# A change to a kernel

A Trainium2 kernel in raw Bass. Each change is traced through the code before it is run; then its result is given, and at the end why.

## The inputs

The reference program's inputs, by name, type and shape:

~~~text
L0_attn_x: float32 [8, 1024, 128]
L0_attn_W_disp: float32 [128, 256]
L0_attn_W_val: float32 [128, 128]
L0_attn_rel_pos_emb: float32 [64, 16]
L0_attn_W_strain: float32 [16, 16]
L0_attn_W_pos: float32 [16, 16]
L0_attn_W_bond: float32 [16, 1]
L0_attn_W_dmg: float32 [16, 16]
L0_attn_b_dmg: float32 [16]
L0_attn_W_dmg_out: float32 [16, 1]
L0_attn_b_dmg_out: float32 [1]
L0_attn_W_cproj: float32 [128, 128]
L0_ffn_router_w: float32 [160, 128]
L0_ffn_expert_bias: float32 [160]
L0_ffn_w_gate: float32 [160, 64, 128]
L0_ffn_w_down: float32 [160, 128, 64]
L0_ffn_w_gate_shared: float32 [64, 128]
L0_ffn_w_down_shared: float32 [128, 64]
~~~

## The kernel

This version passes the check below. Parts that the changes do not touch are left out, as marked.

~~~python
from collections import namedtuple
from contextlib import ExitStack
import concourse.bass as bass
from concourse import mybir
F32 = mybir.dt.float32
BF16 = mybir.dt.bfloat16
I32 = mybir.dt.int32
U32 = mybir.dt.uint32
ALU = mybir.AluOpType
ACT = mybir.ActivationFunctionType
AX = mybir.AxisListType
P = 128
NEG = -1.0e30
LN_EPS = 1e-5
GATE_EPS = 1e-9
ROUTED_SCALE = 2.5
FAR = -1.0e9
TOPK = 8
POOL_ITEMS = (3,)
Programs = namedtuple("Programs", "sync gpsimd scalar vector tensor")
BIASED = (6, 14)
def moe_attention_layer(nc, x, w_dispT, w_val, relT, w_strain, w_pos, w_bond, w_dmg, b_dmg,
                        w_dmg_out, b_dmg_out, w_cproj, router_wT, expert_bias, w_expert,
                        w_gate_sharedT, w_down_sharedT, out):
    B, T, C = x.shape
    D, E = relT.shape[1], relT.shape[0]
    H = w_dispT.shape[0] // E
    HS = C // H
    NE = router_wT.shape[1]
    I = w_gate_sharedT.shape[1]
    HG = 2
    HH = H // HG
    TC = 512
    CB = T // TC
    NCH = B * CB
    J = TC // P
    NBLK = NCH * J
    NTOK = B * T
    PAD = D
    SW = TC + PAD
    NTILE = NTOK * TOPK // P + NE
    NSLOT = NTILE * P
    TB = 4
    NBATCH = NTILE // TB
    ZR = NSLOT // NCH // P
    BUF = 8
    BANDW = P * HH
    HALF = P // 2
    assert C == P and HH * E == P and D == HALF and NTILE % (BUF * TB) == 0
    with ExitStack() as ctx:
        def dram(name, shape, dt=F32):
            return nc.dram_tensor(name, shape, dt).ap()
        def sem(name):
            return ctx.enter_context(nc.semaphore(name))
# ... lines 55 to 65 left out
        def chunk_rows(t, it):
            return t[bass.ds(it * TC, TC), :].rearrange("(j p) c -> p j c", p=P)
        held = sem("held")
        def some(n):
            return not isinstance(n, int) or n > 0
        def peeled(e, n, body):
            body(0)
            with e.Fori(1, n) as i:
                body(i)
        def ahead(e, n, body):
            body(0)
            with e.Fori(1, n - 1) as i:
                body(i)
            body(n - 1, last=True)
        def sb(name, shape, dt=F32, c=ctx):
            return c.enter_context(nc.sbuf_tensor(name, shape, dt))
        ident = sb("ident", [P, P])
        gates_all = sb("gates_all", [P, NBLK * TOPK])
        slots_all = sb("slots_all", [P, NBLK * TOPK])
# ... lines 85 to 106 left out
        with ExitStack() as c:
# ... lines 108 to 116 left out
            psw = c.enter_context(nc.psum_tensor("psw", [P, 5, 512], F32))
# ... lines 118 to 124 left out
            with nc.Block() as block:
# ... lines 126 to 147 left out
                def _(pool):
# ... lines 149 to 153 left out
                    pool.affine_select(out=bm[:], in_=bm[:], compare_op=ALU.is_ge, fill=0.0, base=E - 1,
                                       pattern=[[E, HH]], channel_multiplier=-1).then_inc(blockmask_ready, 1)
                    pool.memset(ident[:], 0.0).then_inc(pool_step, 1)
                    pool.memset(mask_sb[:], 0.0).then_inc(pool_step, 1)
                    pool.memset(tri[:], 1.0)
# ... lines 159 to 161 left out
                    pool.affine_select(out=mask_sb[:], in_=mask_sb[:], compare_op=ALU.is_ge, fill=NEG,
                                       base=-(D - 1), pattern=[[1, D]], channel_multiplier=1).then_inc(pool_step, 1)
                    pool.affine_select(out=ident[:], in_=ident[:], compare_op=ALU.not_equal, fill=1.0, base=0,
                                       pattern=[[-1, P]], channel_multiplier=1)
                    pool.affine_select(out=tri[:], in_=tri[:], compare_op=ALU.is_gt, fill=0.0, base=0,
# ... lines 167 to 193 left out
                def _(pe):
                    pe.wait_ge(loaded, 16 * 15)
                    for ty in range(2):
                        pe.wait_ge(bd_ready, ty + 1)
                        for g in range(HG):
                            pe.matmul(psw[:, ty * HG + g, 0:P], wdT[:, g, :], bd[:, ty, :], start=True, stop=True)
                    pe.matmul(psw[:, 4, 0:D], wpos_sb[:], rel_sb[:], start=True, stop=True).then_inc(w1_done, 1)
        with ExitStack() as c:
# ... lines 202 to 224 left out
            ps_t = c.enter_context(nc.psum_tensor("ps_t", [P, TC], F32))
            ps_s = c.enter_context(nc.psum_tensor("ps_s", [P, 2, TC], F32))
            ps_v = c.enter_context(nc.psum_tensor("ps_v", [P, J, C], F32))
            ps_r = c.enter_context(nc.psum_tensor("ps_r", [P, 2, 512], F32))
            ps_h = c.enter_context(nc.psum_tensor("ps_h", [P, TC], F32))
            ps_y = c.enter_context(nc.psum_tensor("ps_y", [P, J, C], F32))
# ... lines 231 to 243 left out
            STEPS = 3 * J + 10
            def rank_ps(j):
                return ps_r[:, j // 2, (j % 2) * NE:(j % 2 + 1) * NE]
            with nc.Block() as block:
                @block.sync
                def _(sp):
                    def load(it, u):
                        sp.dma_start(xin[:, u], chunk_rows(x_rows, it)).then_inc(x_loaded[u], 16)
# ... lines 252 to 276 left out
                    def root(it):
                        pool.wait_ge(var_ready, it + 1)
                        pool.tensor_tensor(rstd[:], ve[:], mhalf[:], ALU.pow).then_inc(rstd_ready, 1)
# ... lines 280 to 302 left out
                    def copy_turned(it):
                        act.wait_ge(xt_done, it + 1)
                        act.activation(xT[:], ps_t[:], ACT.Copy).then_inc(xt_copied, 1)
# ... lines 306 to 325 left out
                def _(pe):
                    def turn(it):
                        if some(it):
                            pe.wait_ge(xt_copied, it)
                        for j in range(J):
                            pe.wait_ge(xn_ready, J * it + j + 1)
                            t = pe.transpose(ps_t[:, j * P:(j + 1) * P], xn[:, j, :], ident[:])
                        t.then_inc(xt_done, 1)
                    def body(it, last=False):
# ... lines 335 to 373 left out
                    def stats(it, loads, u):
                        if some(16 * loads):
                            dve.wait_ge(x_loaded[u], 16 * loads)
                        for j in range(J):
                            dve.bn_stats(st6[:, j, :], xin[:, u, j, :]).then_inc(stats_ready, 1)
                        dve.wait_ge(stats_ready, 2 * J * it + J)
                        dve.sem_inc(held, 1)
                        for j in range(J):
                            dve.bn_aggr(mv[:, j, :], st6[:, j, :]).then_inc(stats_ready, 1)
                        dve.wait_ge(stats_ready, 2 * J * it + 2 * J)
                        dve.tensor_scalar(ve[:], mv[:, :, 1], LN_EPS, None, ALU.add).then_inc(var_ready, 1)
                    def norm(it, u):
                        dve.wait_ge(rstd_ready, it + 1)
                        if some(16 * it):
                            dve.wait_ge(stored["xn"], 16 * it)
                        if some(it):
                            dve.wait_ge(xt_done, it)
                        for j in range(J):
                            dve.tensor_scalar(xn[:, j, :], xin[:, u, j, :], mv[:, j, 0:1], rstd[:, j:j + 1],
                                              ALU.subtract, ALU.mult).then_inc(xn_ready, 1)
# ... lines 394 to 482 left out
                    def then(ins):
                        nonlocal n
                        n += 1
                        ins.then_inc(place_step, 1)
                        if some(n):
                            dve.wait_ge(place_step, n)
# ... lines 489 to 507 left out
                def _(sp):
                    sp.wait_ge(tiles_known, 1)
                    sp.dma_start(tile_expert_dram.rearrange("o (g p) -> p (o g)", p=P), tei[:], allow_slow_non_contiguous=True)\
                        .then_inc(te_stored, 16)
        NS = J * TOPK
        with ExitStack() as c:
            slot_moved, slot_sorted = sem("slot_moved"), sem("slot_sorted")
            with nc.Block() as block:
                @block.sync
                def _(sp):
                    sp.wait_ge(te_stored, 16)
                @block.vector
                def _(dve):
                    def move(it):
                        ranks = ranks_all[:, it * J:(it + 1) * J, :]
                        dve.tensor_tensor(ranks, ranks, carry[:].unsqueeze(1).to_broadcast([P, J, NE]), ALU.add)\
                            .then_inc(slot_moved, 1)
                    move(0)
                    for it in range(NCH):
                        if it + 1 < NCH:
                            move(it + 1)
                        dve.wait_ge(slot_moved, it + 1)
                        for j in range(it * J, (it + 1) * J):
                            last = dve.max(slots_all[:, j * TOPK:(j + 1) * TOPK], ranks_all[:, j, :])
                        last.then_inc(slot_sorted, 1)
                    dve.wait_ge(slot_sorted, NCH)
        routing.close()
        start.close()
        NI = 16
        CH = 4
        NSTEP = 2 * NCH
        win_loaded = [sem(f"win_loaded{g}") for g in range(HG)]
        sub_dve, sub_pool, gelu_done, item_done = sem("sub_dve"), sem("sub_pool"), sem("gelu_done"), sem("item_done")
        tanh_done, logits_in = sem("tanh_done"), sem("logits_in")
        turned, tokens_in, max_in, exped = sem("turned"), sem("tokens_in"), sem("max_in"), sem("exped")
        o_scale, o_scaled, o_turned = sem("o_scale"), sem("o_scaled"), sem("o_turned")
        band_out, band_in, band_turned, band_copied = sem("band_out"), sem("band_in"), sem("band_turned"), sem("band_copied")
        av_done, v_loaded, v_spread = sem("av_done"), sem("v_loaded"), sem("v_spread")
        mask_loaded, part_loaded = sem("mask_loaded"), sem("part_loaded")
        o_copied, cproj_done, y_copied = sem("o_copied"), sem("cproj_done"), sem("y_copied")
        y_ready, y_stored = sem("y_ready"), sem("y_stored")
        v_zeroed = sem("v_zeroed")
        here_done = sem("here_done")
        rows_in, slots_here = sem("rows_in"), sem("slots_here")
        scattered = [sem(f"scattered{u}") for u in range(2)]
        gates_here, base_in = sem("gates_here"), sem("base_in")
        gathered = [sem(f"gathered{j}") for j in range(J)]
        weighed, routed_summed, acc_added = sem("weighed"), sem("routed_summed"), sem("acc_added")
        routed_stored = sem("routed_stored")
        te_in = sem("te_in")
        rows_loaded = [sem(f"rows_loaded{u}") for u in range(BUF)]
        experts_loaded = [sem(f"experts_loaded{u}") for u in range(BUF)]
        experts_loaded_pool = [sem(f"experts_loaded_pool{u}") for u in range(BUF)]
        ys_stored = [sem(f"ys_stored{u}") for u in range(BUF)]
        rows_turned, rows_copied, up_done = sem("rows_turned"), sem("rows_copied"), sem("up_done")
        gate_done, hidden_done, down_done = sem("gate_done"), sem("hidden_done"), sem("down_done")
        ys_ready = sem("ys_ready")
        u_dve = sb("u_dve", [P, 4, 8, TC])
        u_pool = sb("u_pool", [P, 2, 8, TC])
        s_win = sb("s_win", [P, HG, 2, SW])
        tanh_sb = sb("tanh_sb", [P, 2, TC])
        lg = sb("lg", [P, 2, CH, TC])
        ml = sb("ml", [P, J, D, HH])
        mx = sb("mx", [P, J, HH])
        oinv = sb("oinv", [P, J, HH])
        o_sb = sb("o_sb", [P, J, C])
        band = sb("band", [P, J, BANDW])
        at_sb = sb("at_sb", [P, 2, 4, P])
        v_raw = sb("v_raw", [P, 2 * J, C])
        v_one = sb("v_one", [P, 2 * J, H, HS + 1])
        mask_t = sb("mask_t", [P, D])
        oT_sb = sb("oT_sb", [P, TC])
        part_t = sb("part_t", [P, J, C])
        y_sb = sb("y_sb", [P, J, C])
        slot_now = sb("slot_now", [P, 2, NS], U32)
        xr = sb("xr", [P, 2, J, C])
        yg = sb("yg", [P, NS, C])
        gate_now = sb("gate_now", [P, 2, NS])
        acc = sb("acc", [P, 2, J, C])
        te_sb = sb("te_sb", [1, 6 * P], I32)
        self_gelu = sb("self_gelu", [P, 2])
        self_ready = sem("self_ready")
        ps_4 = ctx.enter_context(nc.psum_tensor("ps_4", [P, 4, TC], F32))
        ps_here = ctx.enter_context(nc.psum_tensor("ps_here", [P, 2, TC], F32))
        ps_2 = ctx.enter_context(nc.psum_tensor("ps_2", [P, 2, TC], F32))
        ps_l, ps_d = ps_4[:, 0:2], ps_4[:, 2]
        ps_acc = ps_4[:, 3].rearrange("p (j c) -> p j c", j=J)
        ps_u = ps_2[:, 0]
        ps_o = ps_2[:, 1, 0:J * HH * (HS + 1)].rearrange("p (j h e) -> p j h e", j=J, h=HH)
        def attention(half):
            first, end = half * NSTEP // 2, (half + 1) * NSTEP // 2
            it0 = first // 2
            biased = ((), BIASED)[half]
            chunk0 = (1 - half) * NCH // 2 - it0
            on_pool = POOL_ITEMS
            NP = len(on_pool)
            dve_of = [sum(q % 4 not in on_pool for q in range(n + 1)) for n in range(NI)]
            pool_of = [n + 1 - dve_of[n] for n in range(NI)]
            ND, NPI = dve_of[-1], pool_of[-1]
            def steps(e, step):
                for s, st in enumerate((("i", "ies", "iesa", "iesat"), ("isa", "iesaty", "iesat", "iesaty"))[half], first):
                    step(s, s // 2, s % 2, st)
                with e.Fori(it0 + 2, it0 + NCH // 2 - 1) as it:
                    for par in range(2):
                        step(it * 2 + par, it, par, ("iesat", "iesaty")[par])
                for s, st in enumerate((("iesat", "iesaty", "et"), ("iesat", "iesaty", "esat", "aty", "t", "y"))[half],
                                       end - 2):
                    step(s, s // 2, s % 2, st)
            def offsets(n):
                return n // 4, 16 * (n // 4) + 8 * (n % 4 // 2), n % 2
            def distances(n):
                return 7 if n >= 14 else 8
            def windows(par, ty, d0, nd):
                row = s_win[:, par, ty, d0 + 1:d0 + 1 + TC]
                return bass.AP(row.tensor, row.offset, [list(row.ap[0]), [1, nd], [1, TC]])
            def item_buffer(n):
                if n % 4 in on_pool:
                    return u_pool[:, (pool_of[n] - 1) % 2]
                return u_dve[:, (dve_of[n] - 1) % 4]
            def buffer_free(n):
                if n % 4 in on_pool:
                    return n + 1 - 8 // NP
                return max(m for m in range(-NI, n) if m % 4 not in on_pool
                           and (m // NI * ND + dve_of[m % NI]) == dve_of[n] - 4) + 1
            def sync(sp):
                def load_windows(b, tc, it, par):
                    if some(it):
                        if some(ND * (2 * it + par - 1)):
                            sp.wait_ge(sub_dve, ND * (2 * it + par - 1))
                            sp.sem_inc(held, 1)
                        if some(NPI * (2 * it + par - 1)):
                            sp.wait_ge(sub_pool, NPI * (2 * it + par - 1))
                            sp.sem_inc(held, 1)
                    for ty in range(2):
                        sp.dma_start(s_win[:, par, ty, :],
                                     s_dram[ty * HG + par, bass.ds(b, 1), :, bass.ds(tc * TC, SW)]
                                     .rearrange("b p t -> p (b t)")).then_inc(win_loaded[par], 16)
                def load_chunk(b, tc, it):
                    if some(4 * it):
                        sp.wait_ge(turned, 8 * it)
                    sp.dma_start(mask_t[:], mask_dram[bass.ds(tc, 1)].rearrange("n p d -> p (n d)"))\
                        .then_inc(mask_loaded, 16)
                    if some(it):
                        sp.wait_ge(v_spread, it)
                    for w in range(2 * J):
                        sp.dma_start(v_raw[:, w, :],
                                     val_dram[bass.ds(b, 1), bass.ds(tc * TC + w * HALF + 1, P), :]
                                     .rearrange("b p c -> p (b c)")).then_inc(v_loaded, 16)
                def band_trip(u):
                    sp.wait_ge(exped, u + 1)
                    sp.sem_inc(held, 1)
                    if some(16 * u):
                        sp.wait_ge(band_in, 16 * u)
                        sp.sem_inc(held, 1)
                    for h in range(2):
                        first = band_dram[0, :, h * HALF:(h + 1) * HALF, :]
                        skewed = bass.AP(first.tensor, first.offset,
                                         [[BANDW + HH, HALF], [P * BANDW, J], [1, D * HH]])
                        sp.dma_start(skewed, ml[h * HALF:(h + 1) * HALF].rearrange("p j d h -> p j (d h)"))\
                            .then_inc(band_out, 16)
                    sp.wait_ge(band_out, 32 * u + 32)
                    sp.sem_inc(held, 1)
# ... lines 670 to 672 left out
                def late(it):
                    return it >= NCH // 2 if isinstance(it, int) else half == 1
                def rows_of(it):
                    if late(it):
                        return chunk_rows(out_rows, it - NCH // 2)
                    return chunk_rows(part_dram, it + NCH // 2)
                def load_part(it):
                    if some(16 * it):
                        sp.wait_ge(y_stored, 16 * it)
                        sp.sem_inc(held, 1)
                    if late(it):
                        if some(16 * (it - it0 + 1)):
                            sp.wait_ge(routed_stored, 16 * (it - it0 + 1))
                            sp.sem_inc(held, 1)
                    sp.dma_start(part_t[:], rows_of(it))\
                        .then_inc(part_loaded, 16)
                def store_y(it):
                    sp.wait_ge(y_ready, it + 1)
                    sp.sem_inc(held, 1)
                    sp.dma_start(rows_of(it), y_sb[:]).then_inc(y_stored, 16)
                def load_rows(it, par):
                    s = 2 * it + par
                    if some(16 * NS * it):
                        sp.wait_ge(scattered[par], 16 * NS * it)
                        sp.sem_inc(held, 1)
                    if some(16 * s):
                        sp.wait_ge(rows_in, 16 * s)
                        sp.sem_inc(held, 1)
                    sp.dma_start(xr[:, par], chunk_rows(xn_dram, s)).then_inc(rows_in, 16)
                def store_routed(t, par):
                    if some(2 * (t - 1)):
                        sp.wait_ge(acc_added, 2 * (t - 1))
                        sp.sem_inc(held, 1)
                    if some(16 * (t - 2)):
                        sp.wait_ge(routed_stored, 16 * (t - 2))
                        sp.sem_inc(held, 1)
                    sp.dma_start(chunk_rows(out_rows, t - 2), acc[:, par]).then_inc(routed_stored, 16)
                def load_base(t, par):
                    if some(16 * (t - 2) if some(t - 2) else 0):
                        sp.wait_ge(routed_stored, 16 * (t - 2) if some(t - 2) else 0)
                        sp.sem_inc(held, 1)
                    if some(16 * (t - 1)):
                        sp.wait_ge(base_in, 16 * (t - 1))
                        sp.sem_inc(held, 1)
                    sp.dma_start(acc[:, 1 - par], chunk_rows(part_dram, t - 1)).then_inc(base_in, 16)
                def routed(it, par):
                    if half == 0:
                        if not late(it):
                            load_rows(it, par)
                        return
                    t = 2 * it + par - first
                    if some(t - 1):
                        store_routed(t, par)
                    if some(t):
                        load_base(t, par)
# ... lines 728 to 748 left out
                if half == 0:
                    chunk(0, 0, NCH // 2, rest=False)
                    for u in range(2):
                        sp.wait_ge(scattered[u], 16 * NS * (NCH // 2))
                    return
                store_routed(NCH, 0)
                load_base(NCH, 0)
                band_trip(end - 2)
                band_trip(end - 1)
                store_routed(NCH + 1, 1)
                sp.wait_ge(routed_stored, 16 * NCH)
                for it in (NCH - 2, NCH - 1):
                    load_part(it)
                    store_y(it)
                sp.wait_ge(y_stored, 16 * NCH)
            def gpsimd(pool):
                if half == 0:
                    pool.memset(v_one[:], 1.0).then_inc(v_zeroed, 1)
                    pool.wait_ge(v_zeroed, 1)
                def spread(it):
                    pool.wait_ge(v_loaded, 16 * 2 * J * (it + 1))
                    if some(16 * it):
                        pool.wait_ge(av_done, 16 * it)
                        pool.sem_inc(held, 1)
                    pool.tensor_copy(v_one[:, :, :, 0:HS], v_raw[:].rearrange("p w (h e) -> p w h e", h=H))\
                        .then_inc(v_spread, 1)
                def route(s, par, j):
                    pool.wait_ge(slots_here, s + 1)
                    pool.sem_inc(held, 1)
                    if half == 0:
                        pool.wait_ge(rows_in, 16 * (s + 1))
                        pool.sem_inc(held, 1)
                        for i in range(j * TOPK, (j + 1) * TOPK):
                            pool.indirect_dma_start(
                                xslot_dram, bass.IndirectOffsetOnAxis(ap=slot_now[:, par, i:i + 1], axis=0),
                                xr[:, par, j, :], None).then_inc(scattered[par], 16)
                    else:
                        if some(s - first):
                            pool.wait_ge(routed_summed, 2 * (s - first - 1) + j // 2 + 1)
                            pool.sem_inc(held, 1)
                        for i in range(j * TOPK, (j + 1) * TOPK):
                            pool.indirect_dma_start(
                                yg[:, i, :], None, yslot_dram,
                                bass.IndirectOffsetOnAxis(ap=slot_now[:, par, i:i + 1], axis=0)).then_inc(gathered[j], 16)
                def step(s, it, par, st):
                    for n in range(NI):
                        cgrp, d0, ty = offsets(n)
                        if "i" in st and n % 4 in on_pool:
                            if pool_of[n] == 1:
                                pool.wait_ge(win_loaded[par], 32 * it + 32)
                            if some(NI * s + buffer_free(n)):
                                pool.wait_ge(item_done, NI * s + buffer_free(n))
                            pool.tensor_tensor(
                                item_buffer(n)[:, 0:distances(n)], windows(par, ty, d0, distances(n)),
                                s_win[:, par, ty, PAD:PAD + TC].unsqueeze(1).to_broadcast([P, distances(n), TC]),
                                ALU.subtract).then_inc(sub_pool, 1)
                        if "y" in st and n == 12:
                            if some(it - 1):
                                pool.wait_ge(y_copied, it - 1)
                            if some(16 * (it - 1)):
                                pool.wait_ge(part_loaded, 16 * (it - 1))
                            pool.tensor_tensor(y_sb[:], y_sb[:], part_t[:], ALU.add).then_inc(y_ready, 1)
                        if "i" in st and n % 4 == 3:
                            route(s, par, n // 4)
                        if "a" in st and n == 7 and par == 0:
                            spread(it - 1)
                steps(pool, step)
            def scalar(act):
                def bring(s, it, par):
                    if half == 0:
                        if some(16 * NS * it):
                            act.wait_ge(scattered[par], 16 * NS * it)
                            act.sem_inc(held, 1)
                    else:
                        if some(2 * (s - first - 1)):
                            act.wait_ge(weighed, 2 * (s - first - 1))
                            act.sem_inc(held, 1)
                    act.activation(slot_now[:, par], slots_all[:, bass.ds((s - first) * NS, NS)], ACT.Copy)\
                        .then_inc(slots_here, 1)
                def gates(s, par):
                    if some(2 * (s - first - 1)):
                        act.wait_ge(weighed, 2 * (s - first - 1))
                    act.activation(gate_now[:, par], gates_all[:, bass.ds((s - first) * NS, NS)], ACT.Copy)\
                        .then_inc(gates_here, 1)
                def step(s, it, par, st):
                    for n in range(NI):
                        cgrp, d0, ty = offsets(n)
                        if "i" in st and n == 0 and isinstance(s, int) and s == first:
                            bring(s, it, par)
                        if half == 1 and "i" in st and n == 6:
                            gates(s, par)
                        if n % 4 == 1 and ("i" in st if n > 1 else "e" in st):
                            k = 4 * s + cgrp - 1
                            act.wait_ge(item_done, 4 * k + 4)
                            if some(k - 1):
                                act.wait_ge(logits_in, k - 1)
                            act.activation(tanh_sb[:, (cgrp - 1) % 2], ps_d[:], ACT.Tanh,
                                           bias=hbout[:], scale=0.5).then_inc(tanh_done, 1)
                        if "i" in st:
                            if n % 4 in on_pool:
                                if some(NPI * s + pool_of[n]):
                                    act.wait_ge(sub_pool, NPI * s + pool_of[n])
                            else:
                                if some(ND * s + dve_of[n]):
                                    act.wait_ge(sub_dve, ND * s + dve_of[n])
                            u = item_buffer(n)[:, 0:distances(n)]
                            if n in biased:
                                for d in range(distances(n)):
                                    last = act.activation(u[:, d, :], u[:, d, :], ACT.Gelu,
                                                          bias=rpos[:, d0 + d:d0 + d + 1])
                                last.then_inc(gelu_done, 1)
                            elif ty:
                                act.activation(u, u, ACT.Gelu, bias=bdmg_sb[:]).then_inc(gelu_done, 1)
                            else:
                                act.activation(u, u, ACT.Gelu).then_inc(gelu_done, 1)
                        if n == 9 and "i" in st and (not isinstance(s, int) or s + 1 < end):
                            bring(s + 1, it + par, 1 - par)
                        if "s" in st and n == 12:
                            act.wait_ge(tokens_in, 4 * s)
                            act.activation(ml[:], ml[:], ACT.Exp).then_inc(exped, 1)
                        for k, u in ((n - 9, s - 2) if n >= 9 and "a" in st else (0, None),
                                     (7, s - 3) if n == 0 and "t" in st else (0, None)):
                            if u is not None:
                                act.wait_ge(band_turned, 8 * u + k + 1)
                                if some(8 * u + k - 1):
                                    act.wait_ge(av_done, 8 * u + k - 1)
                                act.activation(at_sb[:, k % 2].rearrange("p i t -> p (i t)"), ps_u[:], ACT.Copy)\
                                    .then_inc(band_copied, 1)
                        if "y" in st and n == 2:
                            act.wait_ge(o_turned, it - 1)
                            act.activation(oT_sb[:], ps_u[:], ACT.Copy).then_inc(o_copied, 1)
                        if "y" in st and n == 4:
                            if some(it - 1):
                                act.wait_ge(cproj_done, it - 1)
                            if some(16 * (it - 2)):
                                act.wait_ge(y_stored, 16 * (it - 2))
                            act.activation(y_sb[:].rearrange("p j c -> p (j c)"), ps_u[:], ACT.Copy)\
                                .then_inc(y_copied, 1)
                if half == 0:
                    act.activation(self_gelu[:, 0:1], rpos[:, D - 1:D], ACT.Gelu)
                    act.activation(self_gelu[:, 1:2], bdmg_sb[:], ACT.Gelu).then_inc(self_ready, 1)
                steps(act, step)
            def vector(dve):
                def weigh(t, old, pair):
                    if pair == 0:
                        dve.wait_ge(gates_here, t)
                    for j in (2 * pair, 2 * pair + 1):
                        dve.wait_ge(gathered[j], 16 * TOPK * t)
                    rows = slice(2 * pair * TOPK, (2 * pair + 2) * TOPK)
                    dve.tensor_tensor(yg[:, rows, :], yg[:, rows, :],
                                      gate_now[:, old, rows].unsqueeze(2).to_broadcast([P, 2 * TOPK, C]),
                                      ALU.mult).then_inc(weighed, 1)
                def add_base(t, old, pair):
                    dve.wait_ge(routed_summed, 2 * (t - 1) + pair + 1)
                    if pair == 0:
                        dve.wait_ge(base_in, 16 * t)
                    dve.tensor_tensor(acc[:, old, 2 * pair:2 * pair + 2, :], ps_acc[:, 2 * pair:2 * pair + 2, :],
                                      acc[:, old, 2 * pair:2 * pair + 2, :], ALU.add).then_inc(acc_added, 1)
                def step(s, it, par, st):
                    for n in range(NI):
                        cgrp, d0, ty = offsets(n)
                        if half == 1 and "s" in st and n == 3 and some(s - first):
                            add_base(s - first, 1 - par, 0)
                            weigh(s - first, 1 - par, 1)
                        if "i" in st and n % 4 not in on_pool:
                            if dve_of[n] == 1:
                                dve.wait_ge(win_loaded[par], 32 * it + 32)
                                dve.wait_ge(here_done, s + 1)
                            if some(NI * s + buffer_free(n)):
                                dve.wait_ge(item_done, NI * s + buffer_free(n))
                            here = ps_here[:, ty, :]
                            if ty or n in biased:
                                last = dve.tensor_tensor(item_buffer(n)[:, 0:distances(n)],
                                                         windows(par, ty, d0, distances(n)),
                                                         here.unsqueeze(1).to_broadcast([P, distances(n), TC]),
                                                         ALU.subtract)
                            else:
                                for d in range(distances(n)):
                                    last = dve.scalar_tensor_tensor(
                                        out=item_buffer(n)[:, d, :], in0=s_win[:, par, ty, d0 + d + 1:d0 + d + 1 + TC],
                                        scalar=rpos[:, d0 + d:d0 + d + 1], in1=here, op0=ALU.add, op1=ALU.subtract)
                            last.then_inc(sub_dve, 1)
                        if n % 4 == 0 and ("i" in st if n > 4 else "e" in st):
                            k = 4 * s + cgrp - 2
                            dve.wait_ge(tanh_done, k + 1)
                            if n > 4:
                                if some(4 * (s - 1)):
                                    dve.wait_ge(turned, 4 * (s - 1))
                            dve.scalar_tensor_tensor(out=lg[:, par if n > 4 else 1 - par, (cgrp - 2) % 4, :],
                                                     in0=tanh_sb[:, (cgrp - 2) % 2], scalar=-5.0,
                                                     in1=ps_l[:, (cgrp - 2) % 2], op0=ALU.mult,
                                                     op1=ALU.add).then_inc(logits_in, 1)
                        if "s" in st and 8 <= n <= 11:
                            j = n - 8
                            dve.wait_ge(turned, 4 * (s - 1) + j + 1)
                            logit = ps_u[:].rearrange("p (d h) -> p d h", h=HH)
                            dve.tensor_reduce(mx[:, j, :], logit.rearrange("p d h -> p h d"), AX.X, ALU.max)\
                                .then_inc(max_in, 1)
                            if j == 0 and some(32 * (s - 1)):
                                dve.wait_ge(band_out, 32 * (s - 1))
                            dve.wait_ge(max_in, 4 * (s - 1) + j + 1)
                            dve.tensor_tensor(ml[:, j], logit, mx[:, j, :].unsqueeze(1).to_broadcast([P, D, HH]),
                                              ALU.subtract).then_inc(tokens_in, 1)
                        if half == 1 and "s" in st and n == 11 and some(s - first):
                            add_base(s - first, 1 - par, 1)
                        if half == 1 and "i" in st and n == 11:
                            weigh(s - first + 1, par, 0)
                        if "t" in st and n == 6:
                            dve.wait_ge(av_done, 8 * (s - 2))
                            dve.reciprocal(oinv[:], ps_o[:, :, :, HS]).then_inc(o_scale, 1)
                            if par == 1 and some(it - 1 if "y" in st else 0):
                                dve.wait_ge(o_turned, it - 1 if "y" in st else 0)
                            dve.wait_ge(o_scale, s - 2)
                            dve.tensor_tensor(
                                o_sb[:, :, (1 - par) * HALF:(2 - par) * HALF].rearrange("p j (h e) -> p j h e", h=HH),
                                ps_o[:, :, :, 0:HS], oinv[:].unsqueeze(3).to_broadcast([P, J, HH, HS]),
                                ALU.mult).then_inc(o_scaled, 1)
                if half == 1:
                    dve.wait_ge(down_done, NBATCH)
                    for u in range(BUF):
                        dve.wait_ge(ys_stored[u], 16 * (NBATCH // BUF))
                steps(dve, step)
            def tensor(pe):
                def values(u, k, itu, h0):
                    j = k // 2
                    if k == 0:
                        pe.wait_ge(v_spread, itu + 1)
                        if some(u):
                            pe.wait_ge(o_scaled, u)
                    pe.wait_ge(band_copied, 8 * u + k + 1)
                    for i in range(4):
                        h = 4 * (k % 2) + i
                        for half in range(2):
                            tokens = slice(half * HALF, (half + 1) * HALF)
                            last = pe.matmul(ps_o[tokens, j, h, :], at_sb[:, k % 2, i, tokens],
                                             v_one[:, 2 * j + half, h0 + h, :], start=True, stop=True)
                    last.then_inc(av_done, 1)
                def here(s, it, par):
                    if some(ND * s):
                        pe.wait_ge(sub_dve, ND * s)
                    pe.wait_ge(win_loaded[par], 32 * it + 32)
                    for ty in range(2):
                        last = pe.matmul(ps_here[:, ty, :], ident[:], s_win[:, par, ty, PAD:PAD + TC],
                                         start=True, stop=True)
                    last.then_inc(here_done, 1)
                def sum_routed(t, pair):
                    pe.wait_ge(weighed, 2 * (t - 1) + pair + 1)
                    if some(2 * (t - 1) + pair - 1):
                        pe.wait_ge(acc_added, 2 * (t - 1) + pair - 1)
                    picked = yg[:].rearrange("p (j k) c -> p j k c", j=J)
                    for k in range(TOPK):
                        last = pe.matmul(ps_acc[:, 2 * pair:2 * pair + 2, :], ident[:],
                                         picked[:, 2 * pair:2 * pair + 2, k, :],
                                         start=(k == 0), stop=(k == TOPK - 1))
                    last.then_inc(routed_summed, 1)
                def step(s, it, par, st):
                    more = "i" in st and (not isinstance(s, int) or s + 1 < end)
                    for n in range(NI):
                        cgrp, d0, ty = offsets(n)
                        if "i" in st:
                            if n % 4 == 0:
                                if some(4 * s + cgrp - 1):
                                    pe.wait_ge(logits_in, 4 * s + cgrp - 1)
                            if n % 4 == 1:
                                if some(4 * s + cgrp):
                                    pe.wait_ge(tanh_done, 4 * s + cgrp)
                            pe.wait_ge(gelu_done, NI * s + n + 1)
                            for d in range(8):
                                q, g = (d0 + d) % 16 // 4, d % 4
                                logit = ps_d if ty else ps_l[:, cgrp % 2]
                                terms = item_buffer(n)[:, d, :] if d < distances(n) else \
                                    self_gelu[:, ty:ty + 1].to_broadcast([P, TC])
                                last = pe.matmul(logit[32 * g:32 * g + 32, :], wsel[:, ty, q, :], terms,
                                                 start=(q == 0), stop=(q == 3))
                            last.then_inc(item_done, 1)
                        if half == 1 and "s" in st and n == 2 and some(s - first):
                            sum_routed(s - first, 1)
                        if half == 1 and "i" in st and n == 11:
                            sum_routed(s - first + 1, 0)
                        if more and n == 12:
                            here(s + 1, it + par, 1 - par)
                        if "t" in st and n < 2:
                            values(s - 3, 6 + n, it - 1 if par else it - 2, HH - HH * par)
                        if "y" in st and n == 1:
                            if some(s - 3):
                                pe.wait_ge(o_scaled, s - 3)
                            if some(8 * (s - 2) if "t" in st or "a" in st else 8 * (s - 3)):
                                pe.wait_ge(band_copied, 8 * (s - 2) if "t" in st or "a" in st else 8 * (s - 3))
                            for j in range(J):
                                last = pe.transpose(ps_u[:, j * P:(j + 1) * P], o_sb[:, j, :], ident[:])
                            last.then_inc(o_turned, 1)
                        if "y" in st and n == 3:
                            if some(it - 1):
                                pe.wait_ge(o_copied, it - 1)
                            for j in range(J):
                                last = pe.matmul(ps_u[:, j * P:(j + 1) * P], oT_sb[:, j * P:(j + 1) * P], wc_sb[:],
                                                 start=True, stop=True)
                            last.then_inc(cproj_done, 1)
                        if "s" in st and 4 <= n <= 7:
                            j = n - 4
                            if j == 0:
                                if some(4 * s):
                                    pe.wait_ge(logits_in, 4 * s)
                                if "y" in st:
                                    pe.wait_ge(y_copied, it - 1)
                                if "t" in st:
                                    if some(8 * (s - 2)):
                                        pe.wait_ge(band_copied, 8 * (s - 2))
                            if some(4 * (s - 1) + j):
                                pe.wait_ge(tokens_in, 4 * (s - 1) + j)
                            if j == 0:
                                pe.wait_ge(mask_loaded, 16 * ((it if par else it - 1) + 1))
                                pe.matmul(ps_u[:].rearrange("p (d h) -> p d h", h=HH), ident[:],
                                          mask_t[:].unsqueeze(2).to_broadcast([P, D, HH]), start=True, stop=False)
                            for g in range(CH):
                                tokens = lg[:, 1 - par, g, j * P:(j + 1) * P]
                                logit = ps_u[:, P * g:P * g + P].rearrange("p (q g h) -> p g q h", g=4, h=HH)
                                if j == 0:
                                    last = pe.matmul(logit, tokens, ident[:], start=False, stop=(g == CH - 1))
                                else:
                                    last = pe.transpose(logit, tokens, ident[:])
                            last.then_inc(turned, 1)
                        if "a" in st and n >= 8:
                            k = n - 8
# ... lines 1073 to 1081 left out
                            for i in range(4):
                                last = pe.transpose(ps_u[:, i * P:(i + 1) * P],
                                                    band[:, k // 2, 4 * (k % 2) + i:BANDW:HH], ident[:])
                            last.then_inc(band_turned, 1)
                            if k >= 2:
                                values(s - 2, k - 2, it - 1, HH * par)
                if half == 1:
                    pe.wait_ge(ys_ready, NBATCH)
                here(first, it0, 0)
                if half == 0:
                    pe.wait_ge(self_ready, 1)
                steps(pe, step)
            return Programs(sync, gpsimd, scalar, vector, tensor)
        def experts():
            xs, we, ys = (u_dve[:, b].rearrange("p b (i c) -> p b i c", c=C) for b in range(3))
            xsT, sg, hs = (u_pool[:, 0, 2 * b:2 * b + 2, :] for b in range(3))
            ps_x, ps_e = ps_here, ps_2
            ps_z = ps_4[:].rearrange("p (u h) f -> p u h f", u=2)
            def slot_rows(t, n):
                return t[bass.ds(n * TB * P, TB * P), :].rearrange("(i p) c -> p i c", p=P)
            def batches(e, stages):
                def step(k, u):
                    for lag, stage in stages:
                        kk, uu = (k, u - lag) if u >= lag else (k - 1, u - lag + BUF)
                        if some(kk + 1) and some(NBATCH // BUF - kk if isinstance(kk, int) else 1):
                            stage(BUF * kk + uu, kk, uu)
# ... lines 1108 to 1114 left out
            def load_experts(e, loaded_by, n, k, u, tiles):
                if some(n - (BUF - 1)):
                    e.wait_ge(down_done, n - (BUF - 1))
                    e.sem_inc(held, 1)
                for i in tiles:
                    row = e.value_load(te_sb[0:1, bass.ds(n * TB + i, 1)], min_val=0, max_val=NE - 1)
                    e.dma_start(we[:, u, i, :], w_expert[bass.ds(row, 1)].rearrange("e p f -> p (e f)"))\
                        .then_inc(loaded_by[u], 16)
            def sync(sp):
                sp.dma_start(te_sb[:], tile_expert_dram).then_inc(te_in, 16)
                sp.wait_ge(te_in, 16)
                sp.wait_ge(item_done, NI * NSTEP // 2)
                def load(n, k, u):
                    if some(n - (BUF - 1)):
                        sp.wait_ge(rows_turned, n - (BUF - 1))
                    sp.dma_start(xs[:, u], slot_rows(xslot_dram, n)).then_inc(rows_loaded[u], 16)
                    load_experts(sp, experts_loaded, n, k, u, (0, 1))
                batches(sp, [(0, load)])
            def tensor(pe):
                def turn(n, k, u):
                    pe.wait_ge(rows_loaded[u], 16 * k + 16)
                    if some(n - 1):
                        pe.wait_ge(rows_copied, n - 1)
                    for i in range(TB):
                        last = pe.transpose(ps_x[:, u % 2, i * P:(i + 1) * P], xs[:, u, i, :], ident[:])
                    last.then_inc(rows_turned, 1)
                def up(n, k, u):
                    pe.wait_ge(experts_loaded[u], 16 * (TB - 1) * (k + 1))
                    pe.wait_ge(experts_loaded_pool[u], 16 * (k + 1))
                    pe.wait_ge(rows_copied, n + 1)
                    if some(n - 1):
                        pe.wait_ge(hidden_done, n - 1)
                    for i in range(TB):
                        for half in range(2):
                            last = pe.matmul(ps_e[half * I:(half + 1) * I, u % 2, i * P:(i + 1) * P],
                                             we[:, u, i, 0:I], xsT[:, u % 2, i * P:(i + 1) * P],
                                             start=True, stop=True)
                    last.then_inc(up_done, 1)
                def down(n, k, u):
                    pe.wait_ge(hidden_done, n + 1)
                    if some(n - 1):
                        pe.wait_ge(ys_ready, n - 1)
                    for i in range(TB):
                        for half in range(2):
                            rows = slice(half * I, (half + 1) * I)
                            last = pe.matmul(ps_z[:, u % 2, half, i * I:(i + 1) * I],
                                             hs[rows, u % 2, i * P:(i + 1) * P], we[rows, u, i, I:2 * I],
                                             start=True, stop=True)
                    last.then_inc(down_done, 1)
# ... lines 1164 to 1172 left out
                def copy_rows(n, k, u):
                    act.wait_ge(rows_turned, n + 1)
                    if some(n - 1):
                        act.wait_ge(up_done, n - 1)
                    act.activation(xsT[:, u % 2], ps_x[:, u % 2], ACT.Copy).then_inc(rows_copied, 1)
                def gate(n, k, u):
                    act.wait_ge(up_done, n + 1)
                    if some(n - 1):
                        act.wait_ge(hidden_done, n - 1)
                    act.activation(sg[:, u % 2], ps_e[:, u % 2], ACT.Sigmoid).then_inc(gate_done, 1)
                def load(n, k, u):
                    load_experts(act, experts_loaded, n, k, u, (2,))
# ... lines 1185 to 1188 left out
                def hidden(n, k, u):
                    dve.wait_ge(gate_done, n + 1)
                    if some(n - 1):
                        dve.wait_ge(down_done, n - 1)
                    dve.tensor_tensor(hs[:, u % 2], sg[:, u % 2], ps_e[:, u % 2], ALU.mult).then_inc(hidden_done, 1)
                def copy_out(n, k, u):
                    dve.wait_ge(down_done, n + 1)
                    if some(16 * k):
                        dve.wait_ge(ys_stored[u], 16 * k)
                    dve.tensor_copy(ys[:, u].rearrange("p i (h c) -> p h i c", h=2),
                                    ps_z[:, u % 2, :, 0:TB * I].rearrange("p h (i c) -> p h i c", i=TB))\
                        .then_inc(ys_ready, 1)
                batches(dve, [(0, hidden), (1, copy_out)])
            def gpsimd(pool):
                def store(n, k, u):
                    pool.wait_ge(ys_ready, n + 1)
                    pool.dma_start(slot_rows(yslot_dram, n), ys[:, u]).then_inc(ys_stored[u], 16)
                def load(n, k, u):
                    load_experts(pool, experts_loaded_pool, n, k, u, (3,))
                pool.wait_ge(te_in, 16)
                pool.wait_ge(item_done, NI * NSTEP // 2)
                batches(pool, [(0, load), (6, store)])
                for u in range(BUF):
                    pool.wait_ge(ys_stored[u], 16 * (NBATCH // BUF))
# ... lines 1213 to 1216 left out
            def _(sp):
                first_half.sync(sp)
                expert_phase.sync(sp)
                second_half.sync(sp)
            @block.gpsimd
            def _(pool):
                first_half.gpsimd(pool)
                expert_phase.gpsimd(pool)
                second_half.gpsimd(pool)
            @block.scalar
            def _(act):
                first_half.scalar(act)
                expert_phase.scalar(act)
                second_half.scalar(act)
            @block.vector
            def _(dve):
                first_half.vector(dve)
                expert_phase.vector(dve)
                second_half.vector(dve)
            @block.tensor
            def _(pe):
                first_half.tensor(pe)
                expert_phase.tensor(pe)
                second_half.tensor(pe)
_OUT = ((8, 1024, 128), "float32")
def kernel(**inputs):
# ... lines 1243 to 1250 left out
    half = wd.shape[2] // 2
    wd = _np.concatenate([wd[:, :, :half], wd[:, :, half:]], axis=1)
    laid = {
# ... lines 1254 to 1257 left out
        "w_strain": _np.tile(a["attn_W_strain"], (heads, 1)),
        "w_pos": _np.tile(a["attn_W_pos"], (1, heads)),
        "w_bond": _np.tile(a["attn_W_bond"], (heads, 1)),
        "w_dmg": _np.tile(a["attn_W_dmg"], (heads, 1)),
        "b_dmg": _np.tile(a["attn_b_dmg"][:, None], (heads, 1)),
        "w_dmg_out": _np.tile(a["attn_W_dmg_out"], (heads, 1)),
        "b_dmg_out": _np.tile(a["attn_b_dmg_out"][:, None], (128, 1)),
# ... lines 1265 to 1273 left out
    for name, v in laid.items():
        arrays[f"in_{name}"] = _np.ascontiguousarray(v)
        args.append(nc.dram_tensor(f"in_{name}", v.shape, _mybir.dt.from_np(v.dtype), kind="ExternalInput").ap())
    args.append(nc.dram_tensor("out_0", _OUT[0], _mybir.dt.from_np(_np.dtype(_OUT[1])), kind="ExternalOutput").ap())
# ... lines 1278 to 1281 left out
~~~

## The check

Each version is built for the chip and then run in the instruction-level simulator with its race detector on. The run must end, and the outputs must be finite and agree with the reference within bounds. A version can fail by a data race, a semaphore race, a deadlock, NaN or inf, wrong values, a read of memory that it has not written, or a refusal by the build. The simulator fills memory that was never written with NaN and refuses most reads of bytes that still belong to an earlier tile.

## Change 1, to the kernel above

~~~diff
--- before.py
+++ after.py
@@ -582,7 +582,6 @@
         slot_now = sb("slot_now", [P, 2, NS], U32)
         xr = sb("xr", [P, 2, J, C])
         yg = sb("yg", [P, NS, C])
-        gate_now = sb("gate_now", [P, 2, NS])
         acc = sb("acc", [P, 2, J, C])
         te_sb = sb("te_sb", [1, 6 * P], I32)
         self_gelu = sb("self_gelu", [P, 2])
@@ -591,7 +590,8 @@
         ps_here = ctx.enter_context(nc.psum_tensor("ps_here", [P, 2, TC], F32))
         ps_2 = ctx.enter_context(nc.psum_tensor("ps_2", [P, 2, TC], F32))
         ps_l, ps_d = ps_4[:, 0:2], ps_4[:, 2]
-        ps_acc = ps_4[:, 3].rearrange("p (j c) -> p j c", j=J)
+        ps_acc = ps_4[:, 3, 0:2 * C].rearrange("p (j c) -> p j c", j=2)
+        gate_now = ps_4[:, 3, 2 * C:2 * C + 2 * NS].rearrange("p (u k) -> p u k", u=2)
         ps_u = ps_2[:, 0]
         ps_o = ps_2[:, 1, 0:J * HH * (HS + 1)].rearrange("p (j h e) -> p j h e", j=J, h=HH)
         def attention(half):
@@ -826,8 +826,9 @@
                     act.activation(slot_now[:, par], slots_all[:, bass.ds((s - first) * NS, NS)], ACT.Copy)\
                         .then_inc(slots_here, 1)
                 def gates(s, par):
-                    if some(2 * (s - first - 1)):
-                        act.wait_ge(weighed, 2 * (s - first - 1))
+                    if some(2 * (s - first)):
+                        act.wait_ge(weighed, 2 * (s - first))
+                        act.wait_ge(routed_summed, 2 * (s - first))
                     act.activation(gate_now[:, par], gates_all[:, bass.ds((s - first) * NS, NS)], ACT.Copy)\
                         .then_inc(gates_here, 1)
                 def step(s, it, par, st):
@@ -902,7 +903,7 @@
                     dve.wait_ge(routed_summed, 2 * (t - 1) + pair + 1)
                     if pair == 0:
                         dve.wait_ge(base_in, 16 * t)
-                    dve.tensor_tensor(acc[:, old, 2 * pair:2 * pair + 2, :], ps_acc[:, 2 * pair:2 * pair + 2, :],
+                    dve.tensor_tensor(acc[:, old, 2 * pair:2 * pair + 2, :], ps_acc,
                                       acc[:, old, 2 * pair:2 * pair + 2, :], ALU.add).then_inc(acc_added, 1)
                 def step(s, it, par, st):
                     for n in range(NI):
@@ -949,6 +950,8 @@
                             dve.wait_ge(max_in, 4 * (s - 1) + j + 1)
                             dve.tensor_tensor(ml[:, j], logit, mx[:, j, :].unsqueeze(1).to_broadcast([P, D, HH]),
                                               ALU.subtract).then_inc(tokens_in, 1)
+                        if half == 1 and "i" in st and n == 11:
+                            dve.wait_ge(gates_here, s - first + 1)
                         if half == 1 and "s" in st and n == 11 and some(s - first):
                             add_base(s - first, 1 - par, 1)
                         if half == 1 and "i" in st and n == 11:
@@ -997,7 +1000,7 @@
                         pe.wait_ge(acc_added, 2 * (t - 1) + pair - 1)
                     picked = yg[:].rearrange("p (j k) c -> p j k c", j=J)
                     for k in range(TOPK):
-                        last = pe.matmul(ps_acc[:, 2 * pair:2 * pair + 2, :], ident[:],
+                        last = pe.matmul(ps_acc, ident[:],
                                          picked[:, 2 * pair:2 * pair + 2, k, :],
                                          start=(k == 0), stop=(k == TOPK - 1))
                     last.then_inc(routed_summed, 1)
~~~

### Trace

1. The diff, in order.
- The SBUF tensor `gate_now` (256 bytes per partition) goes.
- `ps_acc` shrinks to columns 0 to 255 of bank 3 of `ps_4`, shape [P, 2, 128]. `gate_now` becomes columns 256 to 319 of that bank, shape [P, 2, 32].
- `gates` now waits for `weighed >= 2*(s-first)` and `routed_summed >= 2*(s-first)`, where it waited for `weighed >= 2*(s-first-1)`.
- `add_base` reads all of `ps_acc` for either pair.
- DVE gains `dve.wait_ge(gates_here, s - first + 1)` at n == 11, before the second `add_base`.
- `sum_routed` writes all of `ps_acc` for either pair.

2. Sizes. T=1024 and B=8 give NCH=16 and NSTEP=32, so the second half has first=16 and end=32. NS=32, so 256+64=320 columns fit the 512 of a bank. `acc[:, old, 2*pair:2*pair+2, :]`, `picked[:, 2*pair:2*pair+2, k, :]` and `ps_acc` are all [P, 2, 128]. The matmul writes 256 fp32 columns in one bank.

3. Operands. `weigh` reads `yg` from SBUF and `gate_now` from PSUM, one PSUM tensor input, and writes SBUF. `add_base` likewise has one PSUM input. `gates` is a ScalarE fp32 write to PSUM, a 4-byte dtype. No GpSimd instruction or DMA printed names `gate_now`. All operands are legal.

4. Does one accumulator for both pairs lose a sum? Number the groups g = 2(t-1)+pair. `sum_routed` waits for `acc_added >= g-1`, which covers only group g-2, while group g-1 now sits in the same columns. The other wait is `weighed >= g+1`. DVE's order is: s=16 n=11 `weigh(1,0)`; s=17 n=3 `add_base(1,0)`, `weigh(1,1)`; s=17 n=11 `add_base(1,1)`, `weigh(2,0)`. Group 1 (t=1, pair 1) needs weighed 2, from `weigh(1,1)`, behind `add_base(1,0)`. Group 2 needs weighed 3, from `weigh(2,0)`, behind `add_base(1,1)`. VectorE is a strict FIFO engine, by the Trainium skill's PSUM page, and `weigh` increments at its own completion. The earlier read of `ps_acc` is therefore over. Middle trip t=8: group 15 needs weighed 16, from `weigh(8,1)` after `add_base(8,0)`. Last, s=32 ("esat"): `add_base(16,0)`, `weigh(16,1)`, then group 31, then `add_base(16,1)`. No sum is overwritten early.

5. Does `start=True` damage the gates in the same bank? `sum_routed(t,0)` clears the bank while `weigh(t,1)` still needs its gates. "PSUM — Partial Sum Buffer" in the Trainium skill says such a matmul clears bits over the bank, not data, and unwritten bytes stay readable. Columns 256 to 319 are outside its output. The eight matmuls of a group are the only open accumulation there. ScalarE's write changes no bits and touches no accumulator column. The values survive.

6. Can ScalarE's write meet TensorE in bank 3? Take t=s-first. `gates(s)` waits `routed_summed >= 2t`, so `sum_routed(t,1)` is over. The next writer, `sum_routed(t+1,0)`, waits for `weighed >= 2t+1`, from `weigh(t+1,0)`, and DVE issues that only after `gates_here >= t+1`. For s=17: sums 1 and 2 finished, gates written, weighed 3, then sum 3. Both sides are ordered.

7. Can ScalarE's write meet VectorE there? `add_base(t,0)` and `weigh(t,1)` are finished when `weighed` reaches 2t. `add_base(t,1)` itself waits only for `routed_summed >= 2t`, the same count that releases the gates. The added `dve.wait_ge(gates_here, s - first + 1)` stands in front of it. After that, `gates(s+1)` waits for `weighed >= 2t+2`, which lies behind `add_base(t,1)`, `weigh(t+1,0)`, `add_base(t+1,0)` and `weigh(t+1,1)`. At s=32 there is neither a new wait nor a gates write.

8. VectorE reads of gates against TensorE writes. `weigh(t,1)` follows the wait in `add_base(t,0)` for `routed_summed >= 2(t-1)+1`, so group (t,0) is complete; group (t,1) waits for this `weigh`. `weigh(t+1,0)` follows the wait for 2t in `add_base(t,1)`. For t=1, `weigh(1,0)` has no earlier routed sum beside it. Closed for the bank, not merely for addresses.

9. First use, s=16: `gates` has no wait because `some(0)` is false. Is bank 3 free of the expert phase's `ps_z`? Before n=6, ScalarE waits for `sub_dve >= ND*16+1`, which only second-half VectorE work can reach. VectorE gets there after its `copy_out` work and `dve.wait_ge(down_done, NBATCH)`. TensorE's `down` matmuls and VectorE's reads are both over. In the second half, `ps_l` is banks 0 and 1 and `ps_d` is bank 2, so they keep away.

10. Does the later gates wait close a cycle? At s=17, ScalarE at n=6 wants weighed 2 and routed_summed 2. `weigh(1,1)` stands at VectorE n=3, and ScalarE items 4 and 5 already required `sub_dve` from VectorE n=4 and 5, behind it. So `base_in` and `gathered` gain no new dependence. `sum_routed(1,1)` stands at TensorE n=2, needing gelu items 0 to 2, `tanh_done` 4s (ScalarE n=1) and `logits_in` 4s-1 (VectorE n=0), all before ScalarE n=6. The "y" work at TensorE n=1 needs `o_scaled` and `band_copied` from earlier ScalarE and VectorE places.

11. The opposite direction: VectorE at n=11 waits for `gates` at ScalarE n=6. That gate needs nothing from VectorE past n=5. TensorE n=11 then waits for `weigh(t+1,0)`, and nothing before ScalarE n=6 needs TensorE n=11 of the same step. Middle trip s=24, t=8: the gates want 16 and 16, and VectorE wants `gates_here` 9. Last with "i", s=31: 30 and 30, then 16. The trips run through.

12. Semaphores. `weighed` is incremented by VectorE alone, `routed_summed` by TensorE alone, `gates_here` by ScalarE alone. At the gates wait neither counter can pass 2t, since the next `weigh` needs these gates. No two increments compete. Store and load positions in the SP `chunk` are partly left out, but the diff leaves them alone and step 10 adds no demand on them.

13. Weighing. No fault was found. The riskiest new access is ScalarE's write of `gate_now` into the bank where VectorE's second `add_base` reads; the added wait on `gates_here` closes it, and `routed_summed >= 2*(s-first)` closes the TensorE side. The shared accumulator rests on `weigh` following `add_base` in VectorE order. A pass is forecast; the remaining risk is how strictly the detector credits that order.

Verdict before the run: it passes the check (chance of passing: 88 in 100).

### Result

The version passed the check.

## Why change 1 passed

A near version failed with a data race:

~~~text
PsumBankConflict: PSUM bank conflict (core 0): PE WRITE(ps_2) and the earlier DVE READ(ps_2) both use PSUM bank 7, partitions 0-31, and nothing orders them: the earlier instruction is DVE instruction #2504 and engine PE is only synchronized with DVE instructions through #2503.
Prior Instruction I-8691 : DVE TensorTensor wait:S[gathered1]>=128 out=[dt.float32@yg_set:[[4096, 128], [1, 2048]]] in=[dt.float32@yg_set:[[4096, 128], [1, 2048]], dt.float32@ps_2_set+960:[[1024, 128], [1, 16], [0, 128]]] op=AluOpType.mult  update:S[weighed]++1
[cut]
~~~

From that version to this one (the hunks that bear on the fault; 2 others are left out):

~~~diff
--- before.py
+++ after.py
@@ -591,8 +591,8 @@
         ps_2 = ctx.enter_context(nc.psum_tensor("ps_2", [P, 2, TC], F32))
         ps_l, ps_d = ps_4[:, 0:2], ps_4[:, 2]
-        ps_acc = ps_4[:, 3].rearrange("p (j c) -> p j c", j=J)
+        ps_acc = ps_4[:, 3, 0:2 * C].rearrange("p (j c) -> p j c", j=2)
+        gate_now = ps_4[:, 3, 2 * C:2 * C + 2 * NS].rearrange("p (u k) -> p u k", u=2)
         ps_u = ps_2[:, 0]
         ps_o = ps_2[:, 1, 0:J * HH * (HS + 1)].rearrange("p (j h e) -> p j h e", j=J, h=HH)
-        gate_now = ps_2[:, 1, TC - 2 * NS:TC].rearrange("p (u k) -> p u k", u=2)
         def attention(half):
             first, end = half * NSTEP // 2, (half + 1) * NSTEP // 2
@@ -827,6 +827,7 @@
                         .then_inc(slots_here, 1)
                 def gates(s, par):
-                    if some(2 * (s - first - 1)):
-                        act.wait_ge(weighed, 2 * (s - first - 1))
+                    if some(2 * (s - first)):
+                        act.wait_ge(weighed, 2 * (s - first))
+                        act.wait_ge(routed_summed, 2 * (s - first))
                     act.activation(gate_now[:, par], gates_all[:, bass.ds((s - first) * NS, NS)], ACT.Copy)\
                         .then_inc(gates_here, 1)
@@ -950,4 +951,6 @@
                             dve.tensor_tensor(ml[:, j], logit, mx[:, j, :].unsqueeze(1).to_broadcast([P, D, HH]),
                                               ALU.subtract).then_inc(tokens_in, 1)
+                        if half == 1 and "i" in st and n == 11:
+                            dve.wait_ge(gates_here, s - first + 1)
                         if half == 1 and "s" in st and n == 11 and some(s - first):
                             add_base(s - first, 1 - par, 1)
~~~

Rule, from the message and the Trainium skill's PSUM page: two engines must be ordered on a PSUM bank and quadrant, even at different columns.

The riskiest access is `weigh`, a DVE read of `gate_now` in a bank that PE also writes. In the near version `gate_now` was `ps_2[:, 1, TC - 2 * NS:TC]`, beside `ps_o`. The message's operand `ps_2_set+960` is 512 + 448, and `gathered1` >= 128 is 16 * 8 * 1, so I-8691 is `weigh(1, 0, 0)`. The PE write is likely a `values` matmul into `ps_o` at n = 10 of s = 16, ahead of `sum_routed` in PE's order. `values` waits for `v_spread`, `o_scaled` and `band_copied`, none of which covers that read.

Now the gates lie at `2 * C:2 * C + 2 * NS` of bank 3, whose only PE writer in the second half is `sum_routed`. Its `pe.wait_ge(weighed, 2 * (t - 1) + pair + 1)` stands behind each `weigh`. The ScalarE write gets its own guards: `act.wait_ge(routed_summed, 2 * (s - first))` against PE, `act.wait_ge(weighed, 2 * (s - first))` against earlier DVE reads, and `dve.wait_ge(gates_here, s - first + 1)` before the second `add_base`.

The trace in hindsight. The forecast was right. Steps 6 to 8 decided it: they order ScalarE, VectorE and TensorE in bank 3 pair by pair. Recounted: s = 24 gives t = 8, waits of 16 and 16, then `gates_here` 9; s = 31 gives 30 and 30, then 16; group 15 needs `weighed` 16, group 31 needs 32. 

The pass settles step 13's doubt about the detector: it credits `weigh`'s increment for the DVE read issued before it. Steps 4 and 7 rest on that VectorE order; on a chip it rests on the strict FIFO of the skill pages, not run. Step 12 leaves part of the SP `chunk` unseen, and the run closes that for the simulator.

To carry over. When a small tensor moves into a spare part of a PSUM bank, list every engine's accesses to that whole bank and find a wait for each cross-engine pair. Prefer a bank whose TensorE writer already waits on the tensor's reader, and check the engine that fills it separately.
